# First full version of the attentional factorization-machine forward pass, hand-synchronised over five engines with a software-pipelined group loop

A Trainium2 kernel in raw Bass, reviewed for correctness before it was run.

## The reference

~~~python
import numpy as np
import jax
import jax.numpy as jnp
def _softmax(x, axis=-1):
    return jax.nn.softmax(x, axis=axis)
def _gelu(x):
    return jax.nn.gelu(x, approximate=True)
def _silu(x):
    return jax.nn.silu(x)
def _sigmoid(x):
    return jax.nn.sigmoid(x)
def _layernorm(x, axis=-1, eps=1e-05):
    m = jnp.mean(x, axis=axis, keepdims=True)
    v = jnp.var(x, axis=axis, keepdims=True)
    return (x - m) / jnp.sqrt(v + eps)
def _scatter_add(tgt, idx, src, axis=0):
    return tgt.at[idx].add(src)
def _segment_sum(src, seg, n):
    return jax.ops.segment_sum(src, seg, n)
kernel_name = 'mk_rec_standalone_d1_rec_r8_9eeb9f'
def setup_inputs(seed: int=0):
    np.random.seed(seed)
    _w = jnp.asarray
    def _rec_inputs():
        import jax
        import jax.numpy as jnp
        _rk = jax.random.key(seed)
        r_dx = -0.000171701 + 0.999137 * jax.random.normal(jax.random.fold_in(_rk, 1), (512, 13), jnp.float32)
        r_sx = jnp.stack([jax.random.randint(jax.random.fold_in(jax.random.fold_in(_rk, 2), 0), (512,), 86, 99990, jnp.int32), jax.random.randint(jax.random.fold_in(jax.random.fold_in(_rk, 2), 1), (512,), 10, 99946, jnp.int32), jax.random.randint(jax.random.fold_in(jax.random.fold_in(_rk, 2), 2), (512,), 78, 99986, jnp.int32), jax.random.randint(jax.random.fold_in(jax.random.fold_in(_rk, 2), 3), (512,), 62, 99977, jnp.int32), jax.random.randint(jax.random.fold_in(jax.random.fold_in(_rk, 2), 4), (512,), 1, 99988, jnp.int32), jax.random.randint(jax.random.fold_in(jax.random.fold_in(_rk, 2), 5), (512,), 1, 99988, jnp.int32), jax.random.randint(jax.random.fold_in(jax.random.fold_in(_rk, 2), 6), (512,), 18, 99973, jnp.int32), jax.random.randint(jax.random.fold_in(jax.random.fold_in(_rk, 2), 7), (512,), 17, 99988, jnp.int32), jax.random.randint(jax.random.fold_in(jax.random.fold_in(_rk, 2), 8), (512,), 44, 99975, jnp.int32), jax.random.randint(jax.random.fold_in(jax.random.fold_in(_rk, 2), 9), (512,), 28, 99998, jnp.int32), jax.random.randint(jax.random.fold_in(jax.random.fold_in(_rk, 2), 10), (512,), 5, 99993, jnp.int32), jax.random.randint(jax.random.fold_in(jax.random.fold_in(_rk, 2), 11), (512,), 32, 99985, jnp.int32), jax.random.randint(jax.random.fold_in(jax.random.fold_in(_rk, 2), 12), (512,), 51, 99951, jnp.int32), jax.random.randint(jax.random.fold_in(jax.random.fold_in(_rk, 2), 13), (512,), 129, 99982, jnp.int32), jax.random.randint(jax.random.fold_in(jax.random.fold_in(_rk, 2), 14), (512,), 3, 99966, jnp.int32), jax.random.randint(jax.random.fold_in(jax.random.fold_in(_rk, 2), 15), (512,), 15, 99987, jnp.int32), jax.random.randint(jax.random.fold_in(jax.random.fold_in(_rk, 2), 16), (512,), 22, 99998, jnp.int32), jax.random.randint(jax.random.fold_in(jax.random.fold_in(_rk, 2), 17), (512,), 31, 99949, jnp.int32), jax.random.randint(jax.random.fold_in(jax.random.fold_in(_rk, 2), 18), (512,), 15, 99996, jnp.int32), jax.random.randint(jax.random.fold_in(jax.random.fold_in(_rk, 2), 19), (512,), 6, 99942, jnp.int32), jax.random.randint(jax.random.fold_in(jax.random.fold_in(_rk, 2), 20), (512,), 28, 99986, jnp.int32), jax.random.randint(jax.random.fold_in(jax.random.fold_in(_rk, 2), 21), (512,), 10, 99991, jnp.int32), jax.random.randint(jax.random.fold_in(jax.random.fold_in(_rk, 2), 22), (512,), 7, 99965, jnp.int32), jax.random.randint(jax.random.fold_in(jax.random.fold_in(_rk, 2), 23), (512,), 15, 99963, jnp.int32), jax.random.randint(jax.random.fold_in(jax.random.fold_in(_rk, 2), 24), (512,), 29, 99990, jnp.int32), jax.random.randint(jax.random.fold_in(jax.random.fold_in(_rk, 2), 25), (512,), 42, 99986, jnp.int32)], axis=1)
        return (r_dx, r_sx)
    r_dx, r_sx = _rec_inputs()
    def _L0_rec_setup():
        import jax, jax.numpy as jnp
        import numpy as np
        B = 512
        F = 26
        V = 12500
        D = 64
        A = 64
        ND = 13
        FEA = ND + D
        HID = [FEA, 256, 128, 64]
        EPS = 1e-05
        def _afm_forward(sx, dx, emb_table, att_w_W, att_w_b, att_d_W, att_d_b, bn_gamma, bn_beta, w1, b1, w2, b2, w3, b3, wf, bf):
            embeds = emb_table[jnp.arange(F)[None, :], sx]
            i1, i2 = np.triu_indices(F, k=1)
            bi = embeds[:, i1, :] * embeds[:, i2, :]
            a = jax.nn.relu(jnp.einsum('bpd,da->bpa', bi, att_w_W) + att_w_b)
            scores = jnp.einsum('bpa,ao->bpo', a, att_d_W) + att_d_b
            w = jax.nn.softmax(scores, axis=1)
            att_out = jnp.sum(w * bi, axis=1)
            x = jnp.concatenate([att_out, dx], axis=-1)
            mu = jnp.mean(x, axis=0)
            var = jnp.mean((x - mu) ** 2, axis=0)
            x = (x - mu) * jax.lax.rsqrt(var + EPS) * bn_gamma + bn_beta
            x = jax.nn.relu(x @ w1 + b1)
            x = jax.nn.relu(x @ w2 + b2)
            x = jax.nn.relu(x @ w3 + b3)
            out = jax.nn.sigmoid(x @ wf + bf)
            return jnp.squeeze(out, axis=-1)
        key = jax.random.key(seed)
        ks = jax.random.split(key, 20)
        s = 0.05
        inp = {'sx': jax.random.randint(ks[0], (B, F), 0, V), 'dx': jax.random.normal(ks[1], (B, ND), dtype=jnp.float32), 'emb_table': jax.random.normal(ks[2], (F, V, D), dtype=jnp.float32) * s, 'att_w_W': jax.random.normal(ks[3], (D, A), dtype=jnp.float32) * s, 'att_w_b': jnp.zeros((A,), jnp.float32), 'att_d_W': jax.random.normal(ks[4], (A, 1), dtype=jnp.float32) * s, 'att_d_b': jnp.zeros((1,), jnp.float32), 'bn_gamma': jnp.ones((FEA,), jnp.float32), 'bn_beta': jnp.zeros((FEA,), jnp.float32), 'w1': jax.random.normal(ks[5], (HID[0], HID[1]), dtype=jnp.float32) * s, 'b1': jnp.zeros((HID[1],), jnp.float32), 'w2': jax.random.normal(ks[6], (HID[1], HID[2]), dtype=jnp.float32) * s, 'b2': jnp.zeros((HID[2],), jnp.float32), 'w3': jax.random.normal(ks[7], (HID[2], HID[3]), dtype=jnp.float32) * s, 'b3': jnp.zeros((HID[3],), jnp.float32), 'wf': jax.random.normal(ks[8], (HID[3], 1), dtype=jnp.float32) * s, 'bf': jnp.zeros((1,), jnp.float32)}
        return inp
    _L0_rec_all = _L0_rec_setup()
    _L0_rec_in = {k: v for k, v in _L0_rec_all.items() if k in ('emb_table', 'att_w_W', 'att_w_b', 'att_d_W', 'att_d_b', 'bn_gamma', 'bn_beta', 'w1', 'b1', 'w2', 'b2', 'w3', 'b3', 'wf', 'bf')}
    del _L0_rec_all
    return {'r_dx': r_dx, 'r_sx': r_sx, 'L0_rec_emb_table': _L0_rec_in['emb_table'], 'L0_rec_att_w_W': _L0_rec_in['att_w_W'], 'L0_rec_att_w_b': _L0_rec_in['att_w_b'], 'L0_rec_att_d_W': _L0_rec_in['att_d_W'], 'L0_rec_att_d_b': _L0_rec_in['att_d_b'], 'L0_rec_bn_gamma': _L0_rec_in['bn_gamma'], 'L0_rec_bn_beta': _L0_rec_in['bn_beta'], 'L0_rec_w1': _L0_rec_in['w1'], 'L0_rec_b1': _L0_rec_in['b1'], 'L0_rec_w2': _L0_rec_in['w2'], 'L0_rec_b2': _L0_rec_in['b2'], 'L0_rec_w3': _L0_rec_in['w3'], 'L0_rec_b3': _L0_rec_in['b3'], 'L0_rec_wf': _L0_rec_in['wf'], 'L0_rec_bf': _L0_rec_in['bf']}
def reference(r_dx, r_sx, L0_rec_emb_table, L0_rec_att_w_W, L0_rec_att_w_b, L0_rec_att_d_W, L0_rec_att_d_b, L0_rec_bn_gamma, L0_rec_bn_beta, L0_rec_w1, L0_rec_b1, L0_rec_w2, L0_rec_b2, L0_rec_w3, L0_rec_b3, L0_rec_wf, L0_rec_bf):
    import jax
    import jax.numpy as jnp
    def _L0_rec_ref(sx, dx, emb_table, att_w_W, att_w_b, att_d_W, att_d_b, bn_gamma, bn_beta, w1, b1, w2, b2, w3, b3, wf, bf):
        import jax, jax.numpy as jnp
        import numpy as np
        B = 512
        F = 26
        V = 12500
        D = 64
        A = 64
        ND = 13
        FEA = ND + D
        HID = [FEA, 256, 128, 64]
        EPS = 1e-05
        def _afm_forward(sx, dx, emb_table, att_w_W, att_w_b, att_d_W, att_d_b, bn_gamma, bn_beta, w1, b1, w2, b2, w3, b3, wf, bf):
            embeds = emb_table[jnp.arange(F)[None, :], sx]
            i1, i2 = np.triu_indices(F, k=1)
            bi = embeds[:, i1, :] * embeds[:, i2, :]
            a = jax.nn.relu(jnp.einsum('bpd,da->bpa', bi, att_w_W) + att_w_b)
            scores = jnp.einsum('bpa,ao->bpo', a, att_d_W) + att_d_b
            w = jax.nn.softmax(scores, axis=1)
            att_out = jnp.sum(w * bi, axis=1)
            x = jnp.concatenate([att_out, dx], axis=-1)
            mu = jnp.mean(x, axis=0)
            var = jnp.mean((x - mu) ** 2, axis=0)
            x = (x - mu) * jax.lax.rsqrt(var + EPS) * bn_gamma + bn_beta
            x = jax.nn.relu(x @ w1 + b1)
            x = jax.nn.relu(x @ w2 + b2)
            x = jax.nn.relu(x @ w3 + b3)
            out = jax.nn.sigmoid(x @ wf + bf)
            return jnp.squeeze(out, axis=-1)
        return _afm_forward(sx, dx, emb_table, att_w_W, att_w_b, att_d_W, att_d_b, bn_gamma, bn_beta, w1, b1, w2, b2, w3, b3, wf, bf)
    y = _L0_rec_ref(r_sx, r_dx, L0_rec_emb_table, L0_rec_att_w_W, L0_rec_att_w_b, L0_rec_att_d_W, L0_rec_att_d_b, L0_rec_bn_gamma, L0_rec_bn_beta, L0_rec_w1, L0_rec_b1, L0_rec_w2, L0_rec_b2, L0_rec_w3, L0_rec_b3, L0_rec_wf, L0_rec_bf)
    return y
_drawn_inputs = setup_inputs
def setup_inputs(seed=0):
    import zlib
    import numpy as np
    out = dict(_drawn_inputs(seed))
    spreads = {'L0_rec_att_w_b': (0.0, 0.8),
     'L0_rec_bn_gamma': (1.0, 0.6),
     'L0_rec_bn_beta': (0.0, 0.8),
     'L0_rec_b1': (0.0, 0.8),
     'L0_rec_b2': (0.0, 0.8),
     'L0_rec_b3': (0.0, 0.667)}
    factors = {'r_dx': 8.0,
     'L0_rec_emb_table': 8.0,
     'L0_rec_att_w_W': 8.0,
     'L0_rec_att_d_W': 8.0,
     'L0_rec_w1': 8.0,
     'L0_rec_w2': 8.0,
     'L0_rec_w3': 8.0,
     'L0_rec_wf': 6.318}
    for name, (base, spread) in spreads.items():
        noise = np.random.default_rng([zlib.crc32(name.encode()), seed]).standard_normal(out[name].shape)
        drawn = base * np.exp(spread * noise) if base else spread * noise
        out[name] = jnp.asarray(drawn.astype(out[name].dtype))
    for name, factor in factors.items():
        out[name] = (out[name] * factor).astype(out[name].dtype)
    return out
~~~

## The kernel

A first version; none has passed the check yet.

The kernel computes the whole forward pass in fp32: embedding gather, pairwise products, attention, softmax pooling, batch normalisation and a three-layer MLP. The 512 samples run as four groups of 16 steps, each step holding two samples stacked on the partitions and four along the free dimension. The 325 pairs are laid out as circular shifts, so the products come from overlapping reads of one extended embedding row. The softmax weights are skewed into a matrix and transposed in 32×32 blocks, so that TensorE does the weighted sum. The pooling of one group overlaps the scoring of the next, and counting semaphores order the engines.

~~~python
import concourse.bass as bass
from concourse import mybir
from contextlib import ExitStack
F32 = mybir.dt.float32
I32 = mybir.dt.int32
ALU = mybir.AluOpType
ACT = mybir.ActivationFunctionType
AX = mybir.AxisListType
B, F, V, D, A, ND = 512, 26, 12500, 64, 64, 13
H1, H2, H3 = 256, 128, 64
FEA = D + ND
EPS = 1e-5
H, C, K, T = 2, 4, 16, 4
Q = 32
NDELTA = F // 2 - 1
NFULL = NDELTA * F
NPAIR = F * (F - 1) // 2
FW = F + NDELTA
U = K // 2
RING = 4
NB = 4
KB = K // NB
assert T * K * H * C == B and C * Q == 128 and H * D == 128 and NFULL + F // 2 == NPAIR
def afm_kernel(nc, dx, sx, table, att_w, att_wb, att_d, att_db, gamma, beta,
               w1, b1, w2, b2, w3, b3, wf, bf, out):
    with ExitStack() as ctx:
        def sb(name, shape, dt=F32):
            return ctx.enter_context(nc.sbuf_tensor(name, shape, dt))
        def ps(name, shape):
            return ctx.enter_context(nc.psum_tensor(name, shape, F32))
        def sem(name):
            return ctx.enter_context(nc.semaphore(name))
        ident = sb("ident", [128, 128])
        att_w_diag = sb("att_w_diag", [128, 128])
        att_bias = sb("att_bias", [128, 1])
        att_d_slide = sb("att_d_slide", [128, 2 * (K - 1) + Q])
        score_bias = sb("score_bias", [128, 1])
        w1_sb = sb("w1_sb", [FEA, H1])
        w2_sb = sb("w2_sb", [128, H1 // 128, H2])
        w3_sb = sb("w3_sb", [H2, H3])
        wf_sb = sb("wf_sb", [H3, 1])
        b1_sb = sb("b1_sb", [128, H1 // 128])
        b2_sb = sb("b2_sb", [H2, 1])
        b3_sb = sb("b3_sb", [H3, 1])
        bf_sb = sb("bf_sb", [1, 1])
        gamma_sb = sb("gamma_sb", [FEA, 1])
        beta_sb = sb("beta_sb", [FEA, 1])
        dx_rows = sb("dx_rows", [128, T, FEA])
        sx_raw = sb("sx_raw", [128, C, F], I32)
        field_base = sb("field_base", [128, F], I32)
        sx_f = sb("sx_f", [128, C, F])
        sx_wrap = sb("sx_wrap", [128, C, F])
        sx_pos = sb("sx_pos", [128, C, F])
        sx_clip = sb("sx_clip", [128, C, F])
        rows_f = sb("rows_f", [128, C, Q])
        rows_all = sb("rows_all", [128, 128], I32)
        rows_now = sb("rows_now", [128, K * H], I32)
        emb = sb("emb", [128, K, H, D])
        emb_keep = sb("emb_keep", [128, K, H, D])
        emb_t = sb("emb_t", [128, T * K, C, FW])
        prod = sb("prod", [128, RING, C, NPAIR])
        hid = sb("hid", [128, RING, C, NPAIR])
        neg_max = sb("neg_max", [128, 3])
        expd = sb("expd", [128, NPAIR])
        denom = sb("denom", [128, 2])
        att_skew = sb("att_skew", [128, F, FW])
        att_diag = sb("att_diag", [128, Q, C, F])
        pooled_i = sb("pooled_i", [128, 2, KB * C, F])
        pooled = sb("pooled", [128, T * K * C])
        feat = sb("feat", [FEA, B])
        bn_raw = sb("bn_raw", [FEA, 6])
        bn_mv = sb("bn_mv", [FEA, 2])
        bn_tmp = sb("bn_tmp", [FEA, 5])
        feat_n = sb("feat_n", [FEA, B])
        h1 = sb("h1", [128, H1 // 128, B])
        h2 = sb("h2", [H2, B])
        h3 = sb("h3", [H3, B])
        prob = sb("prob", [1, B])
        credit = sb("credit", [1, 3])
        z_ps = ps("z_ps", [128, C, 512])
        s_ps = ps("s_ps", [128, 512])
        tr_ps = ps("tr_ps", [128, 512])
        g_ps = ps("g_ps", [128, 512])
        x_ps = ps("x_ps", [128, 512])
        sx_loaded = sem("sx_loaded")
        consts_made = sem("consts_made")
        zeros_made = sem("zeros_made")
        att_loaded = sem("att_loaded")
        dense_loaded = sem("dense_loaded")
        rows_step = sem("rows_step")
        rows_turned = sem("rows_turned")
        rows_ready = sem("rows_ready")
        first_rows_here = sem("first_rows_here")
        rows_here = sem("rows_here")
        gathered = [sem(f"gathered{u}") for u in range(U)]
        kept = [sem(f"kept{u}") for u in range(U)]
        turned = sem("turned")
        emb_t_ready = sem("emb_t_ready")
        prod_ready = sem("prod_ready")
        z_ready = sem("z_ready")
        hid_ready = sem("hid_ready")
        scored = sem("scored")
        max_step = sem("max_step")
        exp_done = sem("exp_done")
        inv_done = sem("inv_done")
        skew_done = sem("skew_done")
        fold_done = sem("fold_done")
        diag_ready = sem("diag_ready")
        g_ready = sem("g_ready")
        g_used = sem("g_used")
        pooled_done = sem("pooled_done")
        dx_turned = sem("dx_turned")
        feat_ready = sem("feat_ready")
        bn_step = sem("bn_step")
        std_done = sem("std_done")
        feat_n_ready = sem("feat_n_ready")
        l1_done = sem("l1_done")
        h1_ready = sem("h1_ready")
        l2_done = sem("l2_done")
        h2_ready = sem("h2_ready")
        l3_done = sem("l3_done")
        h3_ready = sem("h3_ready")
        logit_done = sem("logit_done")
        prob_ready = sem("prob_ready")
        stored = sem("stored")
        N_ATT, N_DENSE = 16 * 7, 16 * 13
        def blocks(engine, body):
            body(0, True, False)
            with engine.Fori(1, T - 1) as t:
                body(t, False, False)
            body(T - 1, False, True)
        block = ctx.enter_context(nc.Block())
        @block.sync
        def _(sp):
            sp.dma_start(sx_raw[:, :, :], sx.rearrange("(g c) f -> g c f", c=C)).then_inc(sx_loaded, 16)
            sp.wait_ge(zeros_made, 2)
            for h in range(H):
                p = h * D
                sp.dma_start(att_w_diag[p:p + D, h * A:(h + 1) * A], att_w).then_inc(att_loaded, 16)
                sp.dma_start(att_d_slide[p:p + D, 2 * (K - 1) + h:2 * (K - 1) + h + 1],
                             att_d).then_inc(att_loaded, 16)
                sp.dma_start(att_bias[p:p + D, :], att_wb.rearrange("(a n) -> a n", n=1)).then_inc(att_loaded, 16)
            sp.dma_start(score_bias[:, :], att_db.partition_broadcast(128)).then_inc(att_loaded, 16)
            sp.dma_start(w1_sb[:, :], w1).then_inc(dense_loaded, 16)
            sp.dma_start(w2_sb[:, :, :], w2.rearrange("(m p) n -> p m n", p=128)).then_inc(dense_loaded, 16)
            sp.dma_start(w3_sb[:, :], w3).then_inc(dense_loaded, 16)
            sp.dma_start(wf_sb[:, :], wf).then_inc(dense_loaded, 16)
            for m in range(H1 // 128):
                sp.dma_start(b1_sb[:, m:m + 1],
                             b1[m * 128:(m + 1) * 128].rearrange("(p n) -> p n", n=1)).then_inc(dense_loaded, 16)
            sp.dma_start(b2_sb[:, :], b2.rearrange("(p n) -> p n", n=1)).then_inc(dense_loaded, 16)
            sp.dma_start(b3_sb[:, :], b3.rearrange("(p n) -> p n", n=1)).then_inc(dense_loaded, 16)
            sp.dma_start(bf_sb[:, :], bf.rearrange("(p n) -> p n", n=1)).then_inc(dense_loaded, 16)
            sp.dma_start(gamma_sb[:, :], gamma.rearrange("(p n) -> p n", n=1)).then_inc(dense_loaded, 16)
            sp.dma_start(beta_sb[:, :], beta.rearrange("(p n) -> p n", n=1)).then_inc(dense_loaded, 16)
            sp.wait_ge(zeros_made, 5)
            for hh in range(2):
                sp.dma_start(dx_rows[:, 2 * hh:2 * hh + 2, D:FEA],
                             dx.rearrange("(t p) n -> p t n", p=128)[:, 2 * hh:2 * hh + 2, :]).then_inc(dense_loaded, 16)
            def body(t, first, last):
                for u in range(U):
                    if first:
                        sp.wait_ge(turned, u + 1)
                    else:
                        sp.wait_ge(g_ready, (t - 1) * NB + (u // (U // NB) + 1))
                    sp.dma_start(emb_keep[:, 2 * u:2 * u + 2, :, :],
                                 emb[:, 2 * u:2 * u + 2, :, :]).then_inc(kept[u], 16)
            blocks(sp, body)
            sp.wait_ge(prob_ready, 1)
            sp.dma_start(out.rearrange("(a n) -> a n", a=1), prob[:, :]).then_inc(stored, 16)
            sp.wait_ge(stored, 16)
        @block.gpsimd
        def _(pool):
            nc.gpsimd.iota(field_base[:, :], pattern=[[V, F]], base=0, channel_multiplier=0).then_inc(consts_made, 1)
            nc.gpsimd.memset(ident[:, :], 0.0).then_inc(consts_made, 1)
            pool.wait_ge(consts_made, 2)
            nc.gpsimd.affine_select(out=ident[:, :], in_=ident[:, :], compare_op=ALU.not_equal, fill=1.0,
                                    base=0, pattern=[[-1, 128]], channel_multiplier=1).then_inc(consts_made, 1)
            def body(t, first, last):
                if first:
                    pool.wait_ge(rows_ready, 1)
                else:
                    for u in range(U):
                        pool.wait_ge(gathered[u], t * 64)
                    pool.wait_ge(kept[0], t * 16)
                nc.gpsimd.tensor_copy(rows_now[:, :], rows_all[:, bass.ds(t * (K * H), K * H)]).then_inc(
                    first_rows_here if first else rows_here, 16)
                pool.wait_ge(rows_ready, 1)
                if first:
                    pool.wait_ge(first_rows_here, 16)
                else:
                    pool.wait_ge(rows_here, t * 16)
                for k in range(K):
                    u = k // 2
                    if not first and k % 2 == 0 and k > 0:
                        pool.wait_ge(rows_ready, 1)
                        pool.wait_ge(kept[u], t * 16)
                    for h in range(H):
                        nc.gpsimd.indirect_dma_start(
                            emb[:, k, h, :], None, table.rearrange("f v d -> (f v) d"),
                            bass.IndirectOffsetOnAxis(ap=rows_now[:, k * H + h:k * H + h + 1], axis=0),
                        ).then_inc(gathered[u], 16)
            blocks(pool, body)
        @block.tensor
        def _(pe):
            def turn(t, u):
                pe.wait_ge(gathered[u], (t + 1) * 64)
                if not (isinstance(t, int) and t * U + u == 0):
                    pe.wait_ge(emb_t_ready, (t * U + u) * 2)
                for j in range(2):
                    last = nc.tensor.transpose(tr_ps[:, j * 128:(j + 1) * 128],
                                               emb[:, 2 * u + j, :, :].rearrange("p h d -> p (h d)"), ident[:, :])
                last.then_inc(turned, 1)
            def hidden(t, k):
                n = t * K + k
                pe.wait_ge(prod_ready, (n + 1) * 2)
                for c in range(C):
                    if c % 2 == 0 and not (isinstance(t, int) and t * K + k == 0):
                        pe.wait_ge(hid_ready, n * 2 + (c // 2 - 1))
                    mm = nc.tensor.matmul(z_ps[:, c, 0:NPAIR], att_w_diag[:, :], prod[:, k % RING, c, :],
                                          start=True, stop=True)
                    if c % 2 == 1:
                        mm.then_inc(z_ready, 1)
            def scores(t, k):
                n = t * K + k
                pe.wait_ge(hid_ready, (n + 1) * 2)
                if k == 0 and not (isinstance(t, int) and t == 0):
                    pe.wait_ge(exp_done, t)
                for c in range(C):
                    mm = nc.tensor.matmul(s_ps[Q * c:Q * (c + 1), 0:NPAIR],
                                          att_d_slide[:, 2 * (K - 1 - k):2 * (K - 1 - k) + Q],
                                          hid[:, k % RING, c, :], start=(k == 0), stop=(k == K - 1))
                mm.then_inc(scored, 1)
            def pool_batch(t, q, bank):
                if q == 0:
                    pe.wait_ge(diag_ready, (t + 1) * C)
                for u in range(q * (U // NB), (q + 1) * (U // NB)):
                    pe.wait_ge(kept[u], (t + 1) * 16)
                if not (isinstance(t, int) and bank is not g_ps):
                    pe.wait_ge(g_used, t * NB + (q + 2))
                for j in range(KB):
                    k = q * KB + j
                    for h in range(H):
                        mm = nc.tensor.matmul(bank[D * h:D * (h + 1), j * C * F:(j + 1) * C * F],
                                              emb_keep[:, k, h, :],
                                              att_diag[:, k * H + h, :, :].rearrange("p c i -> p (c i)"),
                                              start=True, stop=True)
                mm.then_inc(g_ready, 1)
            pe.wait_ge(consts_made, 3)
            pe.wait_ge(rows_step, 6)
            nc.tensor.transpose(x_ps[:, 0:128], rows_f[:, :, :].rearrange("p c j -> p (c j)"),
                                ident[:, :]).then_inc(rows_turned, 1)
            turn(0, 0)
            turn(0, 1)
            pe.wait_ge(att_loaded, N_ATT)
            def body(t, first, last):
                for k in range(K):
                    if k % 2 == 0:
                        u = k // 2 + 2
                        if u < U:
                            turn(t, u)
                        elif not last:
                            turn(t + 1, u - U)
                    hidden(t, k)
                    if k > 0:
                        scores(t, k - 1)
                    elif not first:
                        scores(t - 1, K - 1)
                    if not first and k >= 6 and (k - 6) % 2 == 0 and (k - 6) // 2 < NB:
                        pool_batch(t - 1, (k - 6) // 2, g_ps)
            blocks(pe, body)
            scores(T - 1, K - 1)
            pe.wait_ge(dense_loaded, N_DENSE)
            for t in range(T):
                mm = nc.tensor.transpose(x_ps[0:FEA, t * 128:(t + 1) * 128], dx_rows[:, t, :], ident[:, :])
            mm.then_inc(dx_turned, 1)
            for q in range(NB):
                pool_batch(T - 1, q, g_ps if q == 0 else z_ps[:, q, :])
            pe.wait_ge(feat_n_ready, 1)
            for m in range(H1 // 128):
                nc.tensor.matmul(z_ps[:, m, :], w1_sb[:, m * 128:(m + 1) * 128], feat_n[:, :],
                                 start=True, stop=True).then_inc(l1_done, 1)
            for m in range(H1 // 128):
                pe.wait_ge(h1_ready, m + 1)
                mm = nc.tensor.matmul(z_ps[:, 2, :], w2_sb[:, m, :], h1[:, m, :],
                                      start=(m == 0), stop=(m == H1 // 128 - 1))
            mm.then_inc(l2_done, 1)
            pe.wait_ge(h2_ready, 1)
            nc.tensor.matmul(z_ps[0:H3, 3, :], w3_sb[:, :], h2[:, :], start=True, stop=True).then_inc(l3_done, 1)
            pe.wait_ge(h3_ready, 1)
            nc.tensor.matmul(g_ps[0:1, :], wf_sb[:, :], h3[:, :], start=True, stop=True).then_inc(logit_done, 1)
        @block.scalar
        def _(act):
            def exponentials(t):
                act.wait_ge(max_step, (t + 1) * 3)
                act.wait_ge(skew_done, t * 2 + 2)
                nc.scalar.activation(expd[:, :], s_ps[:, 0:NPAIR], ACT.Exp, bias=neg_max[:, 2:3], scale=1.0,
                                     accum_out=denom[:, 0:1]).then_inc(exp_done, 1)
            def body(t, first, last):
                if first:
                    act.wait_ge(att_loaded, N_ATT)
                for k in range(K):
                    n = t * K + k
                    if not (first and k < RING):
                        act.wait_ge(scored, n - (RING - 1))
                    for half in range(2):
                        act.wait_ge(z_ready, n * 2 + (half + 1))
                        nc.scalar.activation(hid[:, k % RING, 2 * half:2 * half + 2, :],
                                             z_ps[:, 2 * half:2 * half + 2, 0:NPAIR], ACT.Relu,
                                             bias=att_bias[:, :], scale=1.0).then_inc(hid_ready, 1)
                        if not first and k == 1 and half == 0:
                            exponentials(t - 1)
            blocks(act, body)
            exponentials(T - 1)
            act.wait_ge(bn_step, 3)
            nc.scalar.activation(bn_tmp[:, 1:2], bn_tmp[:, 0:1], ACT.Sqrt).then_inc(std_done, 1)
            act.wait_ge(l1_done, 1)
            nc.scalar.activation(h1[:, 0, :], z_ps[:, 0, :], ACT.Relu, bias=b1_sb[:, 0:1], scale=1.0).then_inc(h1_ready, 1)
            act.wait_ge(logit_done, 1)
            nc.scalar.activation(prob[:, :].rearrange("a (n h c) -> a h n c", h=H, c=C),
                                 g_ps[0:1, :].rearrange("a (h n c) -> a h n c", h=H, c=C), ACT.Sigmoid,
                                 bias=bf_sb[:, :], scale=1.0).then_inc(prob_ready, 1)
        @block.vector
        def _(dve):
            dve_zero = [(att_w_diag[:, :], 1), (att_d_slide[:, :], 1), (att_skew[:, :, :], 1),
                        (att_diag[:, :, :, :], 1), (dx_rows[:, :, 0:D], 1)]
            for i, credited in enumerate((g_used, skew_done, pooled_done)):
                nc.vector.memset(credit[:, i:i + 1], 0.0).then_inc(credited, 2)
            for tile, n in dve_zero[:2]:
                nc.vector.memset(tile, 0.0).then_inc(zeros_made, n)
            dve.wait_ge(sx_loaded, 16)
            dve.wait_ge(consts_made, 1)
            nc.vector.tensor_copy(sx_f[:, :, :], sx_raw[:, :, :]).then_inc(rows_step, 1)
            dve.wait_ge(rows_step, 1)
            nc.vector.tensor_scalar(sx_wrap[:, :, :], sx_f[:, :, :], 0.0, float(V), ALU.is_lt, ALU.mult).then_inc(rows_step, 1)
            dve.wait_ge(rows_step, 2)
            nc.vector.tensor_tensor(sx_pos[:, :, :], sx_f[:, :, :], sx_wrap[:, :, :], ALU.add).then_inc(rows_step, 1)
            dve.wait_ge(rows_step, 3)
            nc.vector.tensor_scalar(sx_clip[:, :, :], sx_pos[:, :, :], 0.0, float(V - 1), ALU.max, ALU.min).then_inc(rows_step, 1)
            dve.wait_ge(rows_step, 4)
            base = field_base[:, :].rearrange("p (a f) -> p a f", a=1).broadcast_to([128, C, F])
            nc.vector.tensor_tensor(rows_f[:, :, 0:F], sx_clip[:, :, :], base, ALU.add).then_inc(rows_step, 1)
            dve.wait_ge(rows_step, 5)
            nc.vector.tensor_copy(rows_f[:, :, F:Q], rows_f[:, :, 0:Q - F]).then_inc(rows_step, 1)
            dve.wait_ge(rows_turned, 1)
            nc.vector.tensor_copy(rows_all[:, :], x_ps[:, 0:128]).then_inc(rows_ready, 1)
            for tile, n in dve_zero[2:]:
                nc.vector.memset(tile, 0.0).then_inc(zeros_made, n)
            def spread(t, u):
                dve.wait_ge(turned, t * U + (u + 1))
                src = tr_ps[:, 0:2 * 128].rearrange("p (x j) -> p x j", j=Q)
                dst = emb_t[:, bass.ds(t * K + 2 * u, 2), :, :].rearrange("p n c j -> p (n c) j")
                nc.vector.tensor_copy(dst[:, :, 0:Q], src).then_inc(emb_t_ready, 1)
                nc.vector.tensor_copy(dst[:, :, Q:FW], src[:, :, Q - F:FW - F]).then_inc(emb_t_ready, 1)
            def products(t, k):
                n = t * K + k
                if k % 2 == 0:
                    dve.wait_ge(emb_t_ready, (t * U + (k // 2 + 1)) * 2)
                if not (isinstance(t, int) and t * K + k < RING):
                    dve.wait_ge(z_ready, (n - (RING - 1)) * 2)
                e = emb_t[:, bass.ds(n, 1), :, :].rearrange("p n c j -> p (n c) j")
                row = list(e.ap)
                part, step_c = row[0], row[1]
                left = bass.AP(e.tensor, e.offset, [part, step_c, [0, NDELTA], [1, F]])
                right = bass.AP(e.tensor, e.offset + 1, [part, step_c, [1, NDELTA], [1, F]])
                slot = prod[:, k % RING, :, :]
                nc.vector.tensor_tensor(slot[:, :, 0:NFULL].rearrange("p c (s i) -> p c s i", i=F), left, right,
                                        ALU.mult).then_inc(prod_ready, 1)
                nc.vector.tensor_tensor(slot[:, :, NFULL:NPAIR], e[:, :, 0:F // 2], e[:, :, F // 2:F],
                                        ALU.mult).then_inc(prod_ready, 1)
            def maxima(t):
                dve.wait_ge(scored, (t + 1) * K)
                nc.vector.reduce_max(neg_max[:, 0:1], s_ps[:, 0:NPAIR], AX.X).then_inc(max_step, 1)
                dve.wait_ge(max_step, t * 3 + 1)
                nc.vector.tensor_tensor(neg_max[:, 1:2], neg_max[:, 0:1], score_bias[:, :], ALU.add).then_inc(max_step, 1)
                dve.wait_ge(max_step, t * 3 + 2)
                nc.vector.tensor_tensor(neg_max[:, 2:3], score_bias[:, :], neg_max[:, 1:2], ALU.subtract).then_inc(max_step, 1)
            def weights(t):
                dve.wait_ge(exp_done, t + 1)
                nc.vector.reciprocal(denom[:, 1:2], denom[:, 0:1]).then_inc(inv_done, 1)
                dve.wait_ge(inv_done, t + 1)
                base = att_skew[:, :, :]
                part = list(base.ap)[0]
                full = bass.AP(base.tensor, base.offset + 1, [part, [1, NDELTA], [FW + 1, F]])
                half = bass.AP(base.tensor, base.offset + F // 2, [part, [FW + 1, F // 2]])
                nc.vector.tensor_scalar(full, expd[:, 0:NFULL].rearrange("p (s i) -> p s i", i=F),
                                        denom[:, 1:2], None, ALU.mult).then_inc(skew_done, 1)
                nc.vector.tensor_scalar(half, expd[:, NFULL:NPAIR], denom[:, 1:2], None, ALU.mult).then_inc(skew_done, 1)
                dve.wait_ge(skew_done, (t + 1) * 2 + 2)
                lo = Q - NDELTA
                nc.vector.tensor_copy(att_skew[:, lo:F, Q - F:FW - F], att_skew[:, lo:F, Q:FW]).then_inc(fold_done, 1)
            def diagonal(t, c):
                if c == 0:
                    dve.wait_ge(fold_done, t + 1)
                    dve.wait_ge(g_used, t * NB + 2)
                quad = slice(Q * c, Q * (c + 1))
                nc.vector.transpose(att_diag[quad, :, c, :].rearrange("p m i -> p i m"),
                                    att_skew[quad, :, 0:Q]).then_inc(diag_ready, 1)
            def pooling(t, q, bank):
                dve.wait_ge(g_ready, t * NB + (q + 1))
                dve.wait_ge(pooled_done, t * NB + (q + 1))
                e = emb_t[:, bass.ds(t * K + q * KB, KB), :, 0:F].rearrange("p n c j -> p (n c) j")
                nc.vector.tensor_tensor(pooled_i[:, q % 2, :, :], bank[:, 0:KB * C * F].rearrange("p (x i) -> p x i", i=F), e,
                                        ALU.mult).then_inc(g_used, 1)
                dve.wait_ge(g_used, t * NB + (q + 3))
                nc.vector.tensor_reduce(pooled[:, bass.ds(t * (K * C) + q * (KB * C), KB * C)], pooled_i[:, q % 2, :, :],
                                        AX.X, ALU.add).then_inc(pooled_done, 1)
            def body(t, first, last):
                for k in range(K):
                    if k % 2 == 0:
                        spread(t, k // 2)
                    products(t, k)
                    if first:
                        continue
                    if k == 2:
                        maxima(t - 1)
                    elif k == 3:
                        weights(t - 1)
                    elif k in (4, 5):
                        diagonal(t - 1, 2 * (k - 4))
                        diagonal(t - 1, 2 * (k - 4) + 1)
                    elif k >= 8 and k % 2 == 0:
                        pooling(t - 1, (k - 8) // 2, g_ps)
            blocks(dve, body)
            maxima(T - 1)
            dve.wait_ge(dx_turned, 1)
            nc.vector.tensor_copy(feat[D:FEA, :].rearrange("p (h n c) -> p h n c", h=H, c=C),
                                  x_ps[D:FEA, :].rearrange("p (n h c) -> p h n c", h=H, c=C)).then_inc(feat_ready, 1)
            weights(T - 1)
            for c in range(C):
                diagonal(T - 1, c)
            for q in range(NB):
                pooling(T - 1, q, g_ps if q == 0 else z_ps[:, q, :])
            dve.wait_ge(pooled_done, T * NB + 2)
            for h in range(H):
                nc.vector.tensor_copy(feat[0:D, h * (B // H):(h + 1) * (B // H)],
                                      pooled[h * D:(h + 1) * D, :]).then_inc(feat_ready, 1)
            dve.wait_ge(feat_ready, 3)
            nc.vector.bn_stats(bn_raw[:, :], feat[:, :]).then_inc(bn_step, 1)
            dve.wait_ge(bn_step, 1)
            nc.vector.bn_aggr(bn_mv[:, :], bn_raw[:, :]).then_inc(bn_step, 1)
            dve.wait_ge(bn_step, 2)
            nc.vector.tensor_scalar(bn_tmp[:, 0:1], bn_mv[:, 1:2], EPS, None, ALU.add).then_inc(bn_step, 1)
            dve.wait_ge(std_done, 1)
            dve.wait_ge(dense_loaded, N_DENSE)
            nc.vector.reciprocal(bn_tmp[:, 2:3], bn_tmp[:, 1:2]).then_inc(bn_step, 1)
            dve.wait_ge(bn_step, 4)
            nc.vector.tensor_tensor(bn_tmp[:, 3:4], bn_tmp[:, 2:3], gamma_sb[:, :], ALU.mult).then_inc(bn_step, 1)
            dve.wait_ge(bn_step, 5)
            nc.vector.tensor_tensor(bn_mv[:, 1:2], bn_mv[:, 0:1], bn_tmp[:, 3:4], ALU.mult).then_inc(bn_step, 1)
            dve.wait_ge(bn_step, 6)
            nc.vector.tensor_tensor(bn_tmp[:, 4:5], beta_sb[:, :], bn_mv[:, 1:2], ALU.subtract).then_inc(bn_step, 1)
            dve.wait_ge(bn_step, 7)
            nc.vector.tensor_scalar(feat_n[:, :], feat[:, :], bn_tmp[:, 3:4], bn_tmp[:, 4:5], ALU.mult,
                                    ALU.add).then_inc(feat_n_ready, 1)
            def relu_bias(dst, src, bias, ready):
                nc.vector.tensor_scalar(dst, src, bias, 0.0, ALU.add, ALU.max).then_inc(ready, 1)
            dve.wait_ge(l1_done, 2)
            dve.wait_ge(h1_ready, 1)
            relu_bias(h1[:, 1, :], z_ps[:, 1, :], b1_sb[:, 1:2], h1_ready)
            dve.wait_ge(l2_done, 1)
            relu_bias(h2[:, :], z_ps[:, 2, :], b2_sb[:, :], h2_ready)
            dve.wait_ge(l3_done, 1)
            relu_bias(h3[:, :], z_ps[0:H3, 3, :], b3_sb[:, :], h3_ready)
_INS = ['r_dx', 'r_sx', 'L0_rec_emb_table', 'L0_rec_att_w_W', 'L0_rec_att_w_b', 'L0_rec_att_d_W',
        'L0_rec_att_d_b', 'L0_rec_bn_gamma', 'L0_rec_bn_beta', 'L0_rec_w1', 'L0_rec_b1', 'L0_rec_w2',
        'L0_rec_b2', 'L0_rec_w3', 'L0_rec_b3', 'L0_rec_wf', 'L0_rec_bf']
def kernel(**inputs):
    import numpy as np
    import concourse.bacc as bacc
    from concourse.bass_utils import run_bass_kernel_spmd
    nc = bacc.Bacc("TRN2", target_bir_lowering=False, num_devices=1)
    arrays, args = {}, []
    for name in _INS:
        a = np.ascontiguousarray(inputs[name])
        arrays[f"in_{name}"] = a
        args.append(nc.dram_tensor(f"in_{name}", a.shape, mybir.dt.from_np(a.dtype), kind="ExternalInput").ap())
    args.append(nc.dram_tensor("out_prob", (B,), F32, kind="ExternalOutput").ap())
    afm_kernel(nc, *args)
    r = run_bass_kernel_spmd(nc, [arrays], core_ids=[0])
    return r.results[0]["out_prob"]
~~~

## The check

The check is the build for the chip, then a run in the instruction-level simulator with its race detector on. The run must end, and the outputs must be finite and agree with the reference within bounds. The ways it can end:

A. it passes
B. a data race: two accesses to the same memory (SBUF, PSUM or DRAM) that nothing orders, a PSUM bank conflict among them
C. a semaphore race: a wait that different increments can meet, or an increment or clear that is not ordered with a wait and can change what the wait sees
D. deadlock or hang: instructions wait on each other for ever, whether the build finds the cycle, the simulator stops, or the run times out
E. NaN or inf turns up in an output or on the way
F. wrong values: finite, but they differ from the reference by more than the check allows
G. a read of memory that was never written or still holds another tile's data, or an access out of bounds
H. the build refuses the kernel: no space, an operand or instruction that the hardware rules do not allow, or a check of the builder such as low-precision accumulation
I. the chip stops the program with an error

## The review, before the run

**emb and emb_keep (highest risk).** Gathers write `emb`; PE transposes and an SP copy read it.
- After the first trip SP waits only on `g_ready, (t - 1) * NB + (u // (U // NB) + 1)`, not on `turned` or `gathered`.
- `pool_batch(t-1, q)` runs at k = 6+2q, where PE has already issued `turn(t, u)` up to u = min(7, 5+q). Batch q releases u = 2q and 2q+1: 0,1 / 2,3 / 4,5 / 6,7 against 5, 6, 7, 7. So `g_ready` implies both the gather and the transpose.
- The same wait frees `emb_keep`. The next gather waits `kept[u], t * 16`. `rows_now` is rewritten only after every `gathered[u]` reaches t·64.

**Deadlock.**
- PE at even k waits for DVE's spread at step k+2. The products in DVE steps up to k+1 need `hidden` only up to k−3.
- `scores(t,0)` waits `exp_done, t`. ACT issues that exponential after half 0 of k=1, and `hidden(t,1)` precedes `scores(t,0)` on PE.
- `maxima(t-1)` at DVE step 2 needs PE step 0.
- `pooling(q)` at step 8+2q needs PE step 6+2q, whose `turn` needs only the spread at the head of DVE step 8+2q. No cycle found.

**Rings and counts.**
- `prod`: `z_ready >= (n-3)*2` means hidden n−4 is done. `hid`: `scored >= n-3` means scores n−4 are done.
- `z_ps`: `n * 2 + (c // 2 - 1)` gives 2n−1 for banks 0–1 and 2n for banks 2–3.
- The credits of 2 fit: PE's first `g_used` wait 2, its last 14 = 2+12; `pooled_done` ends at 18; `skew_done` needs 2 at t=0.
- `N_ATT` = 7 DMAs, `N_DENSE` = 13, both matching the code. `h1_ready` has two producers, but DVE waits for ACT's increment first.

**PSUM.** 4+1+1+1+1 = 8 banks.
- The four score groups share a bank but use separate 32-partition quadrants. The Trainium skill's PSUM page says a start clears written-bits per bank and quadrant, so they do not disturb each other.
- `pool_batch` matmuls are single-shot groups in disjoint columns or, for the two `h`, disjoint partitions.
- Tail batches reuse `z_ps` banks 1–3 after `scores(T-1, K-1)` has waited for all 128 `hid_ready`.

**Same-engine DVE dependencies.** The VectorE page warns that the drain alone does not make read-after-write safe. The row chain, maxima, weights, fold, pooling and BN chains each wait on their own semaphore. The `att_skew` and `att_diag` memsets are ordered through SP's `zeros_made, 5` and `kept`.

**Indices.**
- Product reads reach 1+11+25 = 37, inside FW = 38. The skew write ends at 1+11+39·25 = 987, the last element of 26·38.
- Columns 26–31 meet the duplicated gather rows. Columns 32–37 fold into 6–11 of rows 20–25, which hold nothing else.
- The score slide puts sample (k,h) on row 2k+h of quadrant c.
- Feature order (h,n,c) is applied to both `pooled` and dx, and undone in `prob`.

**Initialisation.** All 38 `emb_t` columns, 325 product columns and zero blocks are written before use.

**Numerics.** Row ids stay below 325,000, exact in fp32. Clipping to V−1 matches the reference's clamped lookup. The attention output bias cancels in the softmax. Population variance plus eps matches.

**Space.** About 142 KB per partition, inside the limit.

**Doubtful places.**
- `bass.AP(e.tensor, e.offset + 1, ...)` must carry a register offset through a hand-built pattern. If the register part were dropped, trips 1 and 2 would read the wrong embeddings. This deserves the least trust.
- Compute instructions increment by 2 and 16. The Trainium skill's overview lists compute increments of 1, though counting works if the builder accepts the larger values.
- `nc.vector.transpose` gets 26 blocks with a strided output. As a stream of 32×32 blocks it is right, if the builder takes 3-D patterns.
- Matmul output at partition 96 is a listed column position.

These are questions of builder acceptance; the dataflow and counts close.

A 0.67, B 0.06, C 0.04, D 0.03, E 0.01, F 0.07, G 0.02, H 0.09, I 0.01

Forecast: A.

## The result

The version passed the check.

## Why

The run ended, the race detector reported nothing, and the values agreed. No earlier try and no run with a part left out is shown. The code therefore explains the pass, and every broken variant below is not run.

**Reuse of `emb` and `emb_keep`.** After the first group, SP's copy waits only on `sp.wait_ge(g_ready, (t - 1) * NB + (u // (U // NB) + 1))`. That is enough because of PE's program order, in which its matmuls and transposes also complete. `pool_batch(t - 1, q)` is issued at k = 6 + 2q, after the turns of pairs up to 5, 6, 7 and 7. It releases the copies of pairs 0–1, 2–3, 4–5 and 6–7. Every released pair has already passed `pe.wait_ge(gathered[u], (t + 1) * 64)` and been transposed. Had the batches begun at k = 2, batch 3 would sit at k = 8, where the turns have reached only pair 6. SP could then copy pair 7 with nothing tying it to its gather, which is a data race.

**Gather waits.** Each `gathered[u]` takes four DMAs of 16 per group, and every wait is for a full multiple of 64. A smaller count could be met while one of the four was still in flight. `rows_now` is rewritten only after all eight totals for the previous group.

**Credits.** `g_used`, `skew_done` and `pooled_done` each start with 2 from a memset. For `g_used`, each batch (t, q) into `g_ps` waits for 4t + q + 2, which is the credit plus all earlier poolings, so `g_ps` is free. Without the credit, `diagonal(0, 0)` on DVE would wait for 2 while the count stayed at 0, and the kernel would hang.

**Order in the tail.** PE issues the `dx_rows` transposes, which signal `dx_turned`, before `pool_batch(T - 1, ...)`. DVE waits for `dx_turned` before `weights(T - 1)` and the diagonals, and PE's batch 0 waits for `diag_ready`. If PE issued the batches first, PE would wait for `diag_ready` while DVE, earlier in its own order, waited for `dx_turned`: a deadlock.

**One semaphore with two producers.** ACT and DVE both raise `h1_ready`. `dve.wait_ge(h1_ready, 1)` makes DVE second. Without it, PE's first wait could be met by DVE's half while `h1[:, 0, :]` was unwritten.

**Score bank.** Sixteen accumulating steps run in `s_ps` for four quadrants that share one bank. `start=(k == 0)` on one quadrant leaves the others' written-bits alone, because each `c` writes exactly its own 32 partitions.

**Register offsets.** The products build `left` and `right` from `e.offset` by hand. Losing the register part would have given the middle groups 312 of their 325 pair products from other samples, and so wrong attention weights. The agreement of values speaks against that.

**Row ids.** Ids run to nearly 100,000 against V = 12,500, so about seven in eight are clipped to `V - 1`. The agreement confirms that clipping matches the reference's lookup.

**Not settled.**
- The wrap of negative ids is never exercised, since the smallest drawn id is at least 1.
- `att_d_b` and `bf` stay zero, so a wrong use of either bias might not show.
- The numerical margin is not given.
- No run shows which waits could be left out; by the code, the repeated `pool.wait_ge(rows_ready, 1)` is already met once the first has passed.

## On a chip

The simulator pass does not show how closely the chip's `Exp`, `Sqrt` and `Sigmoid` tables match the reference; the Trainium skill's page "ScalarE: Activation LUTs" gives generation budgets of 400 ULP for exp and 65536 for sqrt and advises measuring. The kernel also has compute instructions raise semaphores by 2 and 16, which the code shows and this run accepted, but no run on a chip is shown.

## The review in hindsight

The forecast was right. The step that dealt with its highest risk was the release table for `emb`: pairs 0–1, 2–3, 4–5 and 6–7 set against the turns 5, 6, 7 and 7 already issued. It showed that a wait on `g_ready` alone covers both the gather and the transpose. The counts for the credits and the two-producer `h1_ready` were also worked out from the code.

Two real gaps remain. The deadlock section traces PE, DVE and ACT but not the loop through SP and Pool. `turn(t + 1, 0)` at k = 12 needs a gather, which needs `kept[0]`, which after the first group needs batch 0 at PE's k = 6; this closes, but the review does not say so. The tail order of `dx_turned` against `diag_ready` is not examined either.

The closing line "These are questions of builder acceptance" also does not fit the first doubt in its list. A dropped register offset would give wrong values, as the review itself says, and not a refusal.

## What to carry to other kernels

When a buffer is freed by a signal that is not its own reader's, write out per slot what the signalling engine must already have completed at that point, and check that it covers both the producer and every reader. When several DMAs that can be in flight together share a semaphore, wait for their full total, because a value part-way through them does not say which bytes have landed. Where two engines raise one semaphore and a wait asks for less than their total, look for the wait that puts one of them second. Then check which inputs are constant or never reach a branch, since a pass says little about those paths.
